# First full version of a DLRM tower in raw Bass: gathers, pairwise dots and a three-layer MLP on five engine programs with hand-placed semaphores

A Trainium2 kernel in raw Bass, reviewed for correctness before it was run.

## The reference

~~~python
import numpy as np
import jax
import jax.numpy as jnp
def _softmax(x, axis=-1):
    return jax.nn.softmax(x, axis=axis)
def _gelu(x):
    return jax.nn.gelu(x, approximate=True)
def _silu(x):
    return jax.nn.silu(x)
def _sigmoid(x):
    return jax.nn.sigmoid(x)
def _layernorm(x, axis=-1, eps=1e-05):
    m = jnp.mean(x, axis=axis, keepdims=True)
    v = jnp.var(x, axis=axis, keepdims=True)
    return (x - m) / jnp.sqrt(v + eps)
def _scatter_add(tgt, idx, src, axis=0):
    return tgt.at[idx].add(src)
def _segment_sum(src, seg, n):
    return jax.ops.segment_sum(src, seg, n)
kernel_name = 'mk_dlrm_tower_d1_rec_r8_3367c5'
def setup_inputs(seed: int=0):
    np.random.seed(seed)
    _w = jnp.asarray
    def _rec_inputs():
        import jax
        import jax.numpy as jnp
        _tk = jax.random.key(seed)
        dense_ctx = jax.random.normal(jax.random.fold_in(_tk, 190), (2048, 16), jnp.float32)
        ids = jnp.stack([jax.random.randint(jax.random.fold_in(_tk, 200 + f), (2048,), 0, v, jnp.int32) for f, v in enumerate([1250, 12500, 12500, 1000, 1000, 1000, 125000, 1000, 1250, 12500, 12500, 1250, 12500, 1000, 1250, 1250, 1250, 12500, 12500, 1000, 1000, 1000, 1250, 12500, 1250, 1250, 1250, 1250, 1250, 1000, 1250, 1250])], axis=1)
        tbl_0 = 0.05 * jax.random.normal(jax.random.fold_in(_tk, 500 + 0), (1250, 128), jnp.float32)
        tbl_1 = 0.05 * jax.random.normal(jax.random.fold_in(_tk, 500 + 1), (12500, 128), jnp.float32)
        tbl_2 = 0.05 * jax.random.normal(jax.random.fold_in(_tk, 500 + 2), (12500, 128), jnp.float32)
        tbl_3 = 0.05 * jax.random.normal(jax.random.fold_in(_tk, 500 + 3), (1000, 128), jnp.float32)
        tbl_4 = 0.05 * jax.random.normal(jax.random.fold_in(_tk, 500 + 4), (1000, 128), jnp.float32)
        tbl_5 = 0.05 * jax.random.normal(jax.random.fold_in(_tk, 500 + 5), (1000, 128), jnp.float32)
        tbl_6 = 0.05 * jax.random.normal(jax.random.fold_in(_tk, 500 + 6), (125000, 128), jnp.float32)
        tbl_7 = 0.05 * jax.random.normal(jax.random.fold_in(_tk, 500 + 7), (1000, 128), jnp.float32)
        tbl_8 = 0.05 * jax.random.normal(jax.random.fold_in(_tk, 500 + 8), (1250, 128), jnp.float32)
        tbl_9 = 0.05 * jax.random.normal(jax.random.fold_in(_tk, 500 + 9), (12500, 128), jnp.float32)
        tbl_10 = 0.05 * jax.random.normal(jax.random.fold_in(_tk, 500 + 10), (12500, 128), jnp.float32)
        tbl_11 = 0.05 * jax.random.normal(jax.random.fold_in(_tk, 500 + 11), (1250, 128), jnp.float32)
        tbl_12 = 0.05 * jax.random.normal(jax.random.fold_in(_tk, 500 + 12), (12500, 128), jnp.float32)
        tbl_13 = 0.05 * jax.random.normal(jax.random.fold_in(_tk, 500 + 13), (1000, 128), jnp.float32)
        tbl_14 = 0.05 * jax.random.normal(jax.random.fold_in(_tk, 500 + 14), (1250, 128), jnp.float32)
        tbl_15 = 0.05 * jax.random.normal(jax.random.fold_in(_tk, 500 + 15), (1250, 128), jnp.float32)
        tbl_16 = 0.05 * jax.random.normal(jax.random.fold_in(_tk, 500 + 16), (1250, 128), jnp.float32)
        tbl_17 = 0.05 * jax.random.normal(jax.random.fold_in(_tk, 500 + 17), (12500, 128), jnp.float32)
        tbl_18 = 0.05 * jax.random.normal(jax.random.fold_in(_tk, 500 + 18), (12500, 128), jnp.float32)
        tbl_19 = 0.05 * jax.random.normal(jax.random.fold_in(_tk, 500 + 19), (1000, 128), jnp.float32)
        tbl_20 = 0.05 * jax.random.normal(jax.random.fold_in(_tk, 500 + 20), (1000, 128), jnp.float32)
        tbl_21 = 0.05 * jax.random.normal(jax.random.fold_in(_tk, 500 + 21), (1000, 128), jnp.float32)
        tbl_22 = 0.05 * jax.random.normal(jax.random.fold_in(_tk, 500 + 22), (1250, 128), jnp.float32)
        tbl_23 = 0.05 * jax.random.normal(jax.random.fold_in(_tk, 500 + 23), (12500, 128), jnp.float32)
        tbl_24 = 0.05 * jax.random.normal(jax.random.fold_in(_tk, 500 + 24), (1250, 128), jnp.float32)
        tbl_25 = 0.05 * jax.random.normal(jax.random.fold_in(_tk, 500 + 25), (1250, 128), jnp.float32)
        tbl_26 = 0.05 * jax.random.normal(jax.random.fold_in(_tk, 500 + 26), (1250, 128), jnp.float32)
        tbl_27 = 0.05 * jax.random.normal(jax.random.fold_in(_tk, 500 + 27), (1250, 128), jnp.float32)
        tbl_28 = 0.05 * jax.random.normal(jax.random.fold_in(_tk, 500 + 28), (1250, 128), jnp.float32)
        tbl_29 = 0.05 * jax.random.normal(jax.random.fold_in(_tk, 500 + 29), (1000, 128), jnp.float32)
        tbl_30 = 0.05 * jax.random.normal(jax.random.fold_in(_tk, 500 + 30), (1250, 128), jnp.float32)
        tbl_31 = 0.05 * jax.random.normal(jax.random.fold_in(_tk, 500 + 31), (1250, 128), jnp.float32)
        _rk = jax.random.fold_in(_tk, 7)
        W_top1 = 0.0441942 * jax.random.normal(jax.random.fold_in(_tk, 801), (512, 512), jnp.float32)
        W_top2 = 0.0441942 * jax.random.normal(jax.random.fold_in(_tk, 802), (512, 256), jnp.float32)
        W_top3 = 0.0625 * jax.random.normal(jax.random.fold_in(_tk, 803), (256, 1), jnp.float32)
        b_top1 = jnp.zeros((512,), jnp.float32)
        b_top2 = jnp.zeros((256,), jnp.float32)
        return (dense_ctx, ids, tbl_0, tbl_1, tbl_2, tbl_3, tbl_4, tbl_5, tbl_6, tbl_7, tbl_8, tbl_9, tbl_10, tbl_11, tbl_12, tbl_13, tbl_14, tbl_15, tbl_16, tbl_17, tbl_18, tbl_19, tbl_20, tbl_21, tbl_22, tbl_23, tbl_24, tbl_25, tbl_26, tbl_27, tbl_28, tbl_29, tbl_30, tbl_31, W_top1, b_top1, W_top2, b_top2, W_top3)
    dense_ctx, ids, tbl_0, tbl_1, tbl_2, tbl_3, tbl_4, tbl_5, tbl_6, tbl_7, tbl_8, tbl_9, tbl_10, tbl_11, tbl_12, tbl_13, tbl_14, tbl_15, tbl_16, tbl_17, tbl_18, tbl_19, tbl_20, tbl_21, tbl_22, tbl_23, tbl_24, tbl_25, tbl_26, tbl_27, tbl_28, tbl_29, tbl_30, tbl_31, W_top1, b_top1, W_top2, b_top2, W_top3 = _rec_inputs()
    def _L0_rec_setup():
        import jax, jax.numpy as jnp
        import numpy as np
        N_FEATS = 32
        EMBED_D = 128
        BATCH = 2048
        SELF_INTERACTION = False
        key = jax.random.key(seed)
        x = jax.random.normal(key, (BATCH, N_FEATS, EMBED_D), dtype=jnp.float32)
        return {'x': x}
    _L0_rec_all = _L0_rec_setup()
    _L0_rec_in = {k: v for k, v in _L0_rec_all.items() if k in ()}
    del _L0_rec_all
    return {'dense_ctx': dense_ctx, 'ids': ids, 'tbl_0': tbl_0, 'tbl_1': tbl_1, 'tbl_2': tbl_2, 'tbl_3': tbl_3, 'tbl_4': tbl_4, 'tbl_5': tbl_5, 'tbl_6': tbl_6, 'tbl_7': tbl_7, 'tbl_8': tbl_8, 'tbl_9': tbl_9, 'tbl_10': tbl_10, 'tbl_11': tbl_11, 'tbl_12': tbl_12, 'tbl_13': tbl_13, 'tbl_14': tbl_14, 'tbl_15': tbl_15, 'tbl_16': tbl_16, 'tbl_17': tbl_17, 'tbl_18': tbl_18, 'tbl_19': tbl_19, 'tbl_20': tbl_20, 'tbl_21': tbl_21, 'tbl_22': tbl_22, 'tbl_23': tbl_23, 'tbl_24': tbl_24, 'tbl_25': tbl_25, 'tbl_26': tbl_26, 'tbl_27': tbl_27, 'tbl_28': tbl_28, 'tbl_29': tbl_29, 'tbl_30': tbl_30, 'tbl_31': tbl_31, 'W_top1': W_top1, 'b_top1': b_top1, 'W_top2': W_top2, 'b_top2': b_top2, 'W_top3': W_top3}
def reference(dense_ctx, ids, tbl_0, tbl_1, tbl_2, tbl_3, tbl_4, tbl_5, tbl_6, tbl_7, tbl_8, tbl_9, tbl_10, tbl_11, tbl_12, tbl_13, tbl_14, tbl_15, tbl_16, tbl_17, tbl_18, tbl_19, tbl_20, tbl_21, tbl_22, tbl_23, tbl_24, tbl_25, tbl_26, tbl_27, tbl_28, tbl_29, tbl_30, tbl_31, W_top1, b_top1, W_top2, b_top2, W_top3):
    import jax
    import jax.numpy as jnp
    def _L0_rec_ref(x):
        import jax, jax.numpy as jnp
        import numpy as np
        N_FEATS = 32
        EMBED_D = 128
        BATCH = 2048
        SELF_INTERACTION = False
        B, N, D = x.shape
        dot = jnp.einsum('bnd,bmd->bnm', x, x)
        k = 0 if SELF_INTERACTION else 1
        iu, ju = jnp.triu_indices(N, k=k)
        flat = dot[:, iu, ju]
        return flat
    e = jnp.stack([tbl_0[ids[:, 0]], tbl_1[ids[:, 1]], tbl_2[ids[:, 2]], tbl_3[ids[:, 3]], tbl_4[ids[:, 4]], tbl_5[ids[:, 5]], tbl_6[ids[:, 6]], tbl_7[ids[:, 7]], tbl_8[ids[:, 8]], tbl_9[ids[:, 9]], tbl_10[ids[:, 10]], tbl_11[ids[:, 11]], tbl_12[ids[:, 12]], tbl_13[ids[:, 13]], tbl_14[ids[:, 14]], tbl_15[ids[:, 15]], tbl_16[ids[:, 16]], tbl_17[ids[:, 17]], tbl_18[ids[:, 18]], tbl_19[ids[:, 19]], tbl_20[ids[:, 20]], tbl_21[ids[:, 21]], tbl_22[ids[:, 22]], tbl_23[ids[:, 23]], tbl_24[ids[:, 24]], tbl_25[ids[:, 25]], tbl_26[ids[:, 26]], tbl_27[ids[:, 27]], tbl_28[ids[:, 28]], tbl_29[ids[:, 29]], tbl_30[ids[:, 30]], tbl_31[ids[:, 31]]], axis=1)
    z = _L0_rec_ref(e)
    z = z.reshape(z.shape[0], -1)
    h = jnp.concatenate([z, dense_ctx], axis=1)
    h = jnp.maximum(h @ W_top1 + b_top1, 0.0)
    h = jnp.maximum(h @ W_top2 + b_top2, 0.0)
    y = h @ W_top3
    return y
_drawn_inputs = setup_inputs
def setup_inputs(seed=0):
    import zlib
    import numpy as np
    out = dict(_drawn_inputs(seed))
    spreads = {'b_top1': (0.0, 0.1), 'b_top2': (0.0, 0.1)}
    factors = {}
    for name, (base, spread) in spreads.items():
        noise = np.random.default_rng([zlib.crc32(name.encode()), seed]).standard_normal(out[name].shape)
        drawn = base * np.exp(spread * noise) if base else spread * noise
        out[name] = jnp.asarray(drawn.astype(out[name].dtype))
    for name, factor in factors.items():
        out[name] = (out[name] * factor).astype(out[name].dtype)
    return out
~~~

## The kernel

A first version; none has passed the check yet.

The kernel walks 2048 samples in eight blocks of two 128-sample tiles. For each tile it gathers 32 embedding rows per sample, transposes them on TensorE, forms each sample's 32×32 Gram matrix in a 32-partition column tile, and spreads the result over eight planes that match a permuted, zero-padded `W_top1`. The dense features occupy the free slot for feature 0 in plane 0. VectorE and ScalarE share the PSUM evacuation, and gathers for the next block run under the current one.

~~~python
from contextlib import ExitStack
import concourse.bass as bass
from concourse import mybir
F32 = mybir.dt.float32
I32 = mybir.dt.int32
ALU = mybir.AluOpType
ACT = mybir.ActivationFunctionType
P = 128
BATCH = 2048
FEATS = 32
DENSE = 16
TILES = BATCH // P
BLOCK_TILES = 2
BLOCKS = TILES // BLOCK_TILES
BS = BLOCK_TILES * P
GROUP = 4
GROUPS = FEATS // GROUP
QUADS = 4
QT = P // QUADS
PLANES = FEATS // QUADS
H1 = 512
H2 = 256
C1 = H1 // P
C2 = H2 // P
DMA = 16
def build(nc, ids, row_counts, tables, dense, eye, w1, b1, w2, b2, w3, out):
    with ExitStack() as ctx:
        def sb(name, shape, dt=F32):
            return ctx.enter_context(nc.sbuf_tensor(name, shape, dt))
        def pb(name, shape):
            return ctx.enter_context(nc.psum_tensor(name, shape, F32))
        def sem(name):
            return ctx.enter_context(nc.semaphore(name))
        ids_sb = sb("ids_sb", [P, TILES, FEATS], I32)
        counts_sb = sb("counts_sb", [P, 2, FEATS])
        wrapped = sb("wrapped", [P, TILES, FEATS])
        rows_all = sb("rows_all", [P, TILES, FEATS], I32)
        rows = [sb(f"rows{h}", [P, FEATS], I32) for h in range(2)]
        gathered = sb("gathered", [P, 2, FEATS, P])
        embT = sb("embT", [P, BS, FEATS])
        pairs = sb("pairs", [P, PLANES, BS])
        dense_sb = sb("dense_sb", [P, TILES, FEATS])
        denseT = sb("denseT", [FEATS, TILES, P])
        eye_sb = sb("eye_sb", [P, P])
        w1_sb = sb("w1_sb", [P, PLANES, H1])
        w2_sb = sb("w2_sb", [P, C1, H2])
        w3_sb = sb("w3_sb", [P, C2])
        b1_sb = sb("b1_sb", [P, C1])
        b2_sb = sb("b2_sb", [P, C2])
        h1T = sb("h1T", [P, C1, BS])
        h2T = sb("h2T", [P, C2, BS])
        y_sb = sb("y_sb", [P, TILES])
        dots = pb("dots", [P, QT, FEATS])
        trans = [pb(f"trans{k}", [P, GROUP, P]) for k in range(2)]
        hidden = [pb(f"hidden{k}", [P, H1]) for k in range(2)]
        y_ps = hidden[0][:, BS:BS + BLOCK_TILES]
        ids_loaded = sem("ids_loaded")
        index_step = sem("index_step")
        rows_ready = sem("rows_ready")
        admitted = sem("admitted")
        dense_loaded = sem("dense_loaded")
        weights_loaded = sem("weights_loaded")
        got = [[sem(f"got{h}_{q}") for q in range(GROUPS)] for h in range(2)]
        dense_turned = sem("dense_turned")
        denseT_ready = sem("denseT_ready")
        turned = sem("turned")
        moved = [sem(f"moved{k}") for k in range(2)]
        dotted = sem("dotted")
        pairs_dve = sem("pairs_dve")
        pairs_act = sem("pairs_act")
        layer_out = sem("layer_out")
        relu_done = sem("relu_done")
        y_out = sem("y_out")
        y_moved = sem("y_moved")
        stored = sem("stored")
        def move_dots(copy, h, quads):
            for s in quads:
                for c in range(QUADS):
                    r = 1 if c == 0 else 0
                    inst = copy(
                        pairs[32 * c:32 * c + 32, r:, h * P + s * QT:h * P + (s + 1) * QT].rearrange("p r t -> p t r"),
                        dots[32 * s:32 * s + 32, :, PLANES * c + r:PLANES * (c + 1)])
            return inst
        block = ctx.enter_context(nc.Block())
        @block.sync
        def _(sp):
            sp.dma_start(ids_sb[:], ids.rearrange("(p t) f -> p t f", t=TILES)).then_inc(ids_loaded, DMA)
            sp.dma_start(counts_sb[:], row_counts).then_inc(ids_loaded, DMA)
            sp.dma_start(eye_sb[:], eye).then_inc(dense_loaded, DMA)
            sp.dma_start(dense_sb[:], dense).then_inc(dense_loaded, DMA)
            for dst, src in ((w1_sb, w1), (w2_sb, w2), (w3_sb, w3), (b1_sb, b1), (b2_sb, b2)):
                sp.dma_start(dst[:], src).then_inc(weights_loaded, DMA)
            sp.wait_ge(y_moved, BLOCKS)
            sp.dma_start(out.rearrange("(p t) o -> p (t o)", t=TILES), y_sb[:]).then_inc(stored, DMA)
            sp.wait_ge(stored, DMA)
        @block.gpsimd
        def _(pool):
            def one_block(k, first):
                for h in range(BLOCK_TILES):
                    pool.wait_ge(rows_ready, 2 * k + (h + 1))
                    pool.sem_inc(admitted)
                    for q in range(GROUPS):
                        if not first:
                            pool.wait_ge(turned, 2 * GROUPS * (k - 1) + (GROUPS * h + q + 1))
                            pool.sem_inc(admitted)
                        for f in range(q * GROUP, (q + 1) * GROUP):
                            nc.gpsimd.indirect_dma_start(
                                out=gathered[:, h, f, :], out_offset=None, in_=tables[f],
                                in_offset=bass.IndirectOffsetOnAxis(ap=rows[h][:, f:f + 1], axis=0),
                            ).then_inc(got[h][q], DMA)
            one_block(0, True)
            with pool.Fori(1, BLOCKS) as k:
                one_block(k, False)
        @block.vector
        def _(dve):
            dve.wait_ge(ids_loaded, 2 * DMA)
            nrows = counts_sb[:, 0:1, :].broadcast_to([P, TILES, FEATS])
            last = counts_sb[:, 1:2, :].broadcast_to([P, TILES, FEATS])
            nc.vector.scalar_tensor_tensor(wrapped[:], ids_sb[:], 0.0, nrows, ALU.is_lt,
                                           ALU.mult).then_inc(index_step, 1)
            dve.wait_ge(index_step, 1)
            nc.vector.tensor_tensor(wrapped[:], wrapped[:], ids_sb[:], ALU.add).then_inc(index_step, 1)
            dve.wait_ge(index_step, 2)
            nc.vector.scalar_tensor_tensor(rows_all[:], wrapped[:], 0.0, last, ALU.max,
                                           ALU.min).then_inc(index_step, 1)
            dve.wait_ge(index_step, 3)
            for h in range(2):
                nc.vector.tensor_copy(rows[h][:], rows_all[:, h, :]).then_inc(rows_ready, 1)
            def one_block(k, more):
                for h in range(BLOCK_TILES):
                    for q in range(0, GROUPS, 2):
                        dve.wait_ge(turned, 2 * GROUPS * k + (GROUPS * h + q + 1))
                        nc.vector.tensor_copy(
                            embT[:, h * P:(h + 1) * P, q * GROUP:(q + 1) * GROUP].rearrange("p b f -> p f b"),
                            trans[0][:]).then_inc(moved[0], 1)
                    if more:
                        dve.wait_ge(turned, 2 * GROUPS * k + GROUPS * (h + 1))
                        nc.vector.tensor_copy(rows[h][:], rows_all[:, bass.ds(2 * k + (2 + h), 1), :].rearrange(
                            "p o f -> p (o f)")).then_inc(rows_ready, 1)
                    dve.wait_ge(dotted, 2 * k + (h + 1))
                    move_dots(nc.vector.tensor_copy, h, (0, 1)).then_inc(pairs_dve, 1)
                dve.wait_ge(y_out, k + 1)
                nc.vector.tensor_copy(y_sb[:, bass.ds(2 * k, 2)], y_ps).then_inc(y_moved, 1)
            with dve.Fori(0, BLOCKS - 1) as k:
                one_block(k, True)
            one_block(BLOCKS - 1, False)
        @block.scalar
        def _(act):
            act.wait_ge(dense_turned, 1)
            for s in range(QUADS):
                inst = nc.scalar.copy(denseT[:, s::QUADS, :], trans[0][32 * s:32 * s + 32, :, :])
            inst.then_inc(denseT_ready, 1)
            act.wait_ge(denseT_ready, 1)
            act.wait_ge(weights_loaded, 5 * DMA)
            def one_block(k):
                for h in range(BLOCK_TILES):
                    for q in range(1, GROUPS, 2):
                        act.wait_ge(turned, 2 * GROUPS * k + (GROUPS * h + q + 1))
                        nc.scalar.copy(
                            embT[:, h * P:(h + 1) * P, q * GROUP:(q + 1) * GROUP].rearrange("p b f -> p f b"),
                            trans[1][:]).then_inc(moved[1], 1)
                    act.wait_ge(dotted, 2 * k + (h + 1))
                    nc.scalar.copy(pairs[0:FEATS, 0, h * P:(h + 1) * P],
                                   denseT[:, bass.ds(2 * k + h, 1), :].rearrange("p o b -> p (o b)"))
                    move_dots(nc.scalar.copy, h, (2, 3)).then_inc(pairs_act, 1)
                for u in range(C1 + C2):
                    c, (dst, bias) = (u, (h1T, b1_sb)) if u < C1 else (u - C1, (h2T, b2_sb))
                    act.wait_ge(layer_out, (C1 + C2) * k + (u + 1))
                    nc.scalar.activation(dst[:, c, :], hidden[u % 2][:, 0:BS], ACT.Relu,
                                         bias=bias[:, c:c + 1]).then_inc(relu_done, 1)
            with act.Fori(0, BLOCKS) as k:
                one_block(k)
        @block.tensor
        def _(pe):
            pe.wait_ge(dense_loaded, 2 * DMA)
            for u in range(TILES // QUADS):
                inst = nc.tensor.transpose(trans[0][:, u, :], dense_sb[:, u * QUADS:(u + 1) * QUADS, :].rearrange(
                    "p t f -> p (t f)"), eye_sb[:])
            inst.then_inc(dense_turned, 1)
            pe.wait_ge(denseT_ready, 1)
            pe.wait_ge(weights_loaded, 5 * DMA)
            def one_block(k):
                half = GROUPS // 2
                for h in range(BLOCK_TILES):
                    for q in range(GROUPS):
                        pe.wait_ge(got[h][q], GROUP * DMA * (k + 1))
                        pe.wait_ge(moved[q % 2], GROUPS * k + (half * h + q // 2))
                        for j in range(GROUP):
                            inst = nc.tensor.transpose(trans[q % 2][:, j, :], gathered[:, h, q * GROUP + j, :],
                                                       eye_sb[:])
                        inst.then_inc(turned, 1)
                    pe.wait_ge(moved[0], GROUPS * k + half * (h + 1))
                    pe.wait_ge(moved[1], GROUPS * k + half * (h + 1))
                    pe.wait_ge(pairs_dve, 2 * k + h)
                    pe.wait_ge(pairs_act, 2 * k + h)
                    for t in range(QT):
                        for s in range(QUADS):
                            e = embT[:, h * P + s * QT + t, :]
                            inst = nc.tensor.matmul(dots[32 * s:32 * s + 32, t, :], e, e, start=True, stop=True)
                    inst.then_inc(dotted, 1)
                pe.wait_ge(pairs_dve, 2 * k + 2)
                pe.wait_ge(pairs_act, 2 * k + 2)
                pe.wait_ge(y_moved, k)
                used = (C1 + C2) * k
                for c in range(C1):
                    if c >= 2:
                        pe.wait_ge(relu_done, used + (c - 1))
                    for r in range(PLANES):
                        inst = nc.tensor.matmul(hidden[c % 2][:, 0:BS], w1_sb[:, r, c * P:(c + 1) * P],
                                                pairs[:, r, :], start=(r == 0), stop=(r == PLANES - 1))
                    inst.then_inc(layer_out, 1)
                pe.wait_ge(relu_done, used + C1)
                for c in range(C2):
                    for r in range(C1):
                        inst = nc.tensor.matmul(hidden[c % 2][:, 0:BS], w2_sb[:, r, c * P:(c + 1) * P],
                                                h1T[:, r, :], start=(r == 0), stop=(r == C1 - 1))
                    inst.then_inc(layer_out, 1)
                pe.wait_ge(relu_done, used + C1 + C2)
                for h in range(BLOCK_TILES):
                    for r in range(C2):
                        inst = nc.tensor.matmul(y_ps[:, h:h + 1], h2T[:, r, h * P:(h + 1) * P], w3_sb[:, r:r + 1],
                                                start=(r == 0), stop=(r == C2 - 1))
                inst.then_inc(y_out, 1)
            with pe.Fori(0, BLOCKS) as k:
                one_block(k)
def pair_rows():
    import numpy as np
    place = np.full((P, PLANES), -1)
    at = 0
    for n in range(FEATS):
        for m in range(n + 1, FEATS):
            place[32 * (m // PLANES) + n, m % PLANES] = at
            at += 1
    place[0:DENSE, 0] = at + np.arange(DENSE)
    return place
def kernel(**inputs):
    import concourse.bacc as bacc
    import numpy as np
    from concourse.bass_utils import run_bass_kernel_spmd
    tables = [np.ascontiguousarray(inputs[f"tbl_{f}"]) for f in range(FEATS)]
    w_top1 = np.asarray(inputs["W_top1"])
    counts = np.array([t.shape[0] for t in tables], np.float32)
    arrays = {
        "ids": np.ascontiguousarray(inputs["ids"]),
        "row_counts": np.ascontiguousarray(np.broadcast_to(np.stack([counts, counts - 1]), (P, 2, FEATS))),
        "dense": np.pad(np.asarray(inputs["dense_ctx"]).reshape(P, TILES, DENSE),
                        ((0, 0), (0, 0), (0, FEATS - DENSE))),
        "eye": np.eye(P, dtype=np.float32),
        "w1": np.ascontiguousarray(np.pad(w_top1, ((0, 1), (0, 0)))[pair_rows()]),
        "b1": np.ascontiguousarray(np.asarray(inputs["b_top1"]).reshape(C1, P).T),
        "w2": np.ascontiguousarray(np.asarray(inputs["W_top2"]).reshape(C1, P, H2).transpose(1, 0, 2)),
        "b2": np.ascontiguousarray(np.asarray(inputs["b_top2"]).reshape(C2, P).T),
        "w3": np.ascontiguousarray(np.asarray(inputs["W_top3"]).reshape(C2, P).T),
    }
    for f, table in enumerate(tables):
        arrays[f"tbl_{f}"] = table
    nc = bacc.Bacc("TRN2", target_bir_lowering=False, num_devices=1)
    ap = {n: nc.dram_tensor(n, a.shape, mybir.dt.from_np(a.dtype), kind="ExternalInput").ap()
          for n, a in arrays.items()}
    out = nc.dram_tensor("y", (BATCH, 1), F32, kind="ExternalOutput").ap()
    build(nc, ap["ids"], ap["row_counts"], [ap[f"tbl_{f}"] for f in range(FEATS)], ap["dense"], ap["eye"],
          ap["w1"], ap["b1"], ap["w2"], ap["b2"], ap["w3"], out)
    return run_bass_kernel_spmd(nc, [arrays], core_ids=[0]).results[0]["y"]
~~~

## The check

The check is the build for the chip, then a run in the instruction-level simulator with its race detector on. The run must end, and the outputs must be finite and agree with the reference within bounds. The ways it can end:

A. it passes
B. a data race: two accesses to the same memory (SBUF, PSUM or DRAM) that nothing orders, a PSUM bank conflict among them
C. a semaphore race: a wait that different increments can meet, or an increment or clear that is not ordered with a wait and can change what the wait sees
D. deadlock or hang: instructions wait on each other for ever, whether the build finds the cycle, the simulator stops, or the run times out
E. NaN or inf turns up in an output or on the way
F. wrong values: finite, but they differ from the reference by more than the check allows
G. a read of memory that was never written or still holds another tile's data, or an access out of bounds
H. the build refuses the kernel: no space, an operand or instruction that the hardware rules do not allow, or a check of the builder such as low-precision accumulation
I. the chip stops the program with an error

## The review, before the run

**Space.** SBUF comes to roughly 115 KiB per partition. PSUM is `dots` with two banks, `trans` with one each and `hidden` with one each, so six of eight. `y_ps` sits in columns 256–257 of `hidden[0]`, beside the 256 columns that the layers use.

**Gather buffers.** `gathered[:, h, f]` is rewritten only after `pool.wait_ge(turned, 2 * GROUPS * (k - 1) + (GROUPS * h + q + 1))`. TensorE raises that count after its own wait on `got[h][q]`. Each `got` gains 4×16 = 64 per trip, and the wait is `GROUP * DMA * (k + 1)`. No DMA of trip k+1 can be issued before the wait of trip k has passed, so a partial sum cannot meet it.

**`rows[h]`.** VectorE rewrites it after `turned` reaches 16k+8(h+1), when all 32 gathers that read it have landed. `rows_ready` is 2 at the start and gains 14 over seven trips, for 16. Pool's last wait is 2·7+2 = 16.

**`trans`.** Even groups go to VectorE and odd groups to ScalarE, each with its own bank and `moved` semaphore. Each semaphore gains 8 per block. The reuse wait 8k+4h+q//2 equals the evacuations that must be done. The early dense use of `trans[0]` closes with `denseT_ready`.

**`embT`.** TensorE waits for both `moved` counts before the dots. The next overwrite needs a `turned` that TensorE raises after those dots in program order. The two writers hold disjoint feature groups.

**`dots` and `pairs`.** TensorE waits for `pairs_dve` and `pairs_act` at 2k+h before writing `dots` again, and at 2k+2 before layer 1. `pairs` is rewritten only after a later `dotted`, which follows layer 1 in TensorE order. VectorE reads partitions 0–63 of the `dots` banks while ScalarE reads 64–127. The Trainium skill's PSUM page says that different quadrants of one bank may be accessed together, so this is legal. It would fail only under a checker that goes by bank alone.

**`hidden`.** Layer 1 chunks 2 and 3 wait for `relu_done` at used+1 and used+2. Layer 2 waits for used+4, the output for used+6, and the next block for `y_moved` ≥ k. Each accumulation group finishes before another `start=True` touches its bank. C1 is even, so `hidden[u % 2]` on ScalarE matches `hidden[c % 2]` on TensorE.

**Same-engine hazards.** The index chain waits on `index_step` between its steps, and `denseT` is waited on before ScalarE reads it. Other multi-instruction steps put the increment on the last instruction of an in-order engine.

**Deadlock.** Block 0 gathers need only the first two `rows_ready` increments. Later gathers need transposes of the previous block, which depend on nothing newer. The relu and output waits follow TensorE's order. No cycle was found.

**Layout.** Sample b = 16p+t holds for ids, dense and output. `pairs[32c+n, m%8]` receives `dots[32s+n, t, m]`, and `place[32 * (m // PLANES) + n, m % PLANES]` agrees with it. There are 496 pairs plus 16 dense rows, which makes 512. Entries with n ≥ m get the zero row through index −1 and are finite. Feature 0 in plane 0 is skipped by `r = 1 if c == 0` and filled from `denseT`, whose rows 16–31 are zero padding. Every element of `pairs` is written before it is read. The weights and biases are reshaped consistently with `h1T` and `h2T`.

**Numerics.** Data stays in fp32. Indices are at most 125000, below 2^24, so the float clamp is exact.

**Least trust.** The builder's acceptance of the less common forms is least certain: 32-column output tiles at partition 96 with fp32, the stepped slice `denseT[:, s::QUADS, :]`, waits on loop-register expressions, and `sem_inc(admitted)`. The PSUM page gives four 32-partition quadrants and the tensor-engine page allows start 96, so the output tiles at partition 96 have no stated prohibition. The concurrent half-and-half read of `dots` comes next.

Chances: A 0.66, B 0.08, C 0.04, D 0.04, E 0.01, F 0.04, G 0.02, H 0.10, I 0.01.

Forecast: A

## The result

The version passed the check.

## Why

The run shows only that the whole version passes. No earlier try and no run with a line removed is shown, so each slip below comes from reading the code and is not run.

**Gather buffers.** Each `got[h][q]` gains 4 × 16 = 64 per trip and TensorE waits for `GROUP * DMA * (k + 1)`. Pool refills `gathered` only after `pool.wait_ge(turned, 2 * GROUPS * (k - 1) + (GROUPS * h + q + 1))`. TensorE raises that count after its own `got` wait, so increments of two trips cannot mix. The wait on `rows_ready` at 2k + (h + 1) before it already implies this for k ≥ 1, since VectorE raises that count after `turned` reaches 16(k - 1) + 8(h + 1). With neither wait, new rows could land on rows not yet transposed.

**Index rows.** VectorE refills `rows[h]` only once `turned` reaches 16k + 8(h+1), by which time all 32 gathers that read it have landed. `rows_ready` starts at 2, gains 14 over seven trips, and ends at 16, which is Pool's last wait. A refill placed before that `turned` wait could change indices that gathers still need.

**Evacuation order.** For each `h`, TensorE transposes eight groups, waits for both `moved` counts, issues the dots, then goes on to the next `h`. VectorE and ScalarE follow the same order: four evacuations, then `dotted`, then the dot copies. The dots of `h = 0` need nothing from `h = 1`, so no cycle forms among these steps. A `moved` target one too high would ask for an evacuation whose transpose TensorE has not yet issued, and would hang.

**`dots`.** VectorE reads quadrants 0 and 1 while ScalarE reads 2 and 3 of the same banks. The PSUM page of the Trainium skill calls accesses in different quadrants of a bank clean, and the run raised no conflict. Giving both engines a common quadrant would break that. TensorE's waits on `pairs_dve` and `pairs_act` at `2 * k + h` hold back the next overwrite.

**`pairs`.** `r = 1 if c == 0 else 0` leaves partitions 0–31 of plane 0 to the `denseT` copy, so every element has exactly one writer. With `r` at 0 throughout, VectorE and ScalarE would both write that region for the columns of quadrants 0 and 1 with no order between them. In the other columns ScalarE would overwrite its own dense values.

**Weight layout.** `np.full((P, PLANES), -1)` makes the unused places pick the row added by `np.pad(w_top1, ((0, 1), (0, 0)))`, which is zero. Without the pad, -1 would pick the last real row and count the diagonal and lower triangle for m ≥ 1: finite, wrong values. The 496 pairs plus 16 dense rows use all 512 real rows.

**`hidden`.** Chunks 2 and 3 wait for `used + 1` and `used + 2`, layer 2 for `used + 4`, the output for `used + 6`. `y_ps` shares the bank of `hidden[0]`, but its matmuls come after every Relu, and the next block waits `pe.wait_ge(y_moved, k)`. A `start=True` there clears bits of a group that has already finished. Dropping the wait for `used + 6` would let TensorE read unwritten or old `h2T`, and could let it write the bank that a Relu is reading.

**Not settled.** Nothing waits on `admitted`, and nothing shown tells whether its increments matter to the build or the race detector. The numeric error and the bounds are not shown either, so the margin is unknown.

## On a chip

No run on a chip is shown, so timing and the real overlap of the two engines on the `dots` banks remain untried. The PSUM page reports that different quadrants of one bank run clean on trn2. That supports the split in `move_dots` but does not test this kernel.

## The review in hindsight

The forecast was right. It rested on pairing most of the reused buffers with the waits that guard them and, for several, putting numbers on both sides, as in "Each `got` gains 4×16 = 64 per trip" and "`rows_ready` is 2 at the start and gains 14 over seven trips". The quadrant argument for `dots` also met a possible bank conflict with a stated rule, though the review still listed that read among the points it trusted least.

The deadlock paragraph is thinner than the rest. "No cycle was found" rests on Pool's side and a general remark. It does not line up the order evacuate, `dotted`, copy in VectorE and ScalarE against TensorE's order, which is needed to show that no cycle exists.

`sem_inc(admitted)` is listed as a builder risk, but the review does not say that no wait reads that semaphore. The largest failing chance, 0.10 for a build refusal, was spread over unusual forms that the build accepted.

## What to carry to other kernels

In a kernel with semaphores placed by hand, write down for each reused buffer the increments per trip and the wait that admits the next writer, then check the first and the last trip. For a DMA semaphore shared by several transfers, also check that increments of two trips cannot mix, for example because no DMA of the next trip can start before the wait of this trip has passed. When two engines drain the same PSUM banks at once, compare them by bank and 32-partition quadrant, as the PSUM page's rule does.
